# A change to a kernel

A Trainium2 kernel in raw Bass. Each change is traced through the code before it is run; then its result is given, and at the end why.

## The inputs

From the reference program:

~~~python
kernel_name = 'mk_early_fusion_embed_d1_tok_img256_r4_ea58ef'
~~~

The reference program's inputs, by name, type and shape:

~~~text
x: float32 [2, 64, 64, 64]
x_txt: int32 [2, 512]
fside_BS_continuous_positions: float32 [2, 512]
L0_tok_qkv_w: float32 [192, 64]
L0_tok_qkv_b: float32 [192]
L0_tok_proj_w: float32 [64, 64]
L0_tok_proj_b: float32 [64]
L0_txt_emb: float32 [64, 64]
L0_txt_locality_shapes: float32 [64, 4]
L0_txt_w1: float32 [128, 64, 7]
L0_txt_b1: float32 [128]
L0_txt_w2: float32 [64, 128, 5]
L0_txt_b2: float32 [64]
L0_txt_w3: float32 [1, 64, 3]
L0_txt_b3: float32 [1]
L0_txt_multiscale_widths: float32 [4]
L0_txt_scale_weights: float32 [4]
L0_attn_ln1_g: float32 [2, 64]
L0_attn_ln1_b: float32 [2, 64]
L0_attn_w_qkv: float32 [2, 64, 192]
L0_attn_w_out: float32 [2, 64, 64]
L0_attn_b_out: float32 [2, 64]
L0_attn_res_w: float32 [2, 8, 1, 33, 1]
L0_attn_ln2_g: float32 [2, 64]
L0_attn_ln2_b: float32 [2, 64]
L0_attn_w1: float32 [2, 64, 128]
L0_attn_b1: float32 [2, 128]
L0_attn_w2: float32 [2, 128, 64]
L0_attn_b2: float32 [2, 64]
L0_ffn_gate_w: float32 [64, 16]
L0_ffn_gate_b: float32 [16]
L0_ffn_w1: float32 [16, 64, 128]
L0_ffn_w2: float32 [16, 64, 128]
L0_ffn_w3: float32 [16, 128, 64]
~~~

## The kernel

This version passes the check below. Parts that the changes do not touch are left out, as marked.

~~~python
from contextlib import ExitStack
import numpy as np
import concourse.bass as bass
from concourse import mybir
F32 = mybir.dt.float32
I32 = mybir.dt.int32
ALU = mybir.AluOpType
ACT = mybir.ActivationFunctionType
AX = mybir.AxisListType
P = 128
B = 2
C = 64
NH = 8
HD = C // NH
IMG = 64
WIN = 8
NT_IMG = IMG * IMG // P
S_TXT = 512
NT = NT_IMG + S_TXT // P
N_TOK = NT * P
M = 64
GROUP = N_TOK // M
CHUNK = 512
NCH = N_TOK // CHUNK
# ... lines 25 to 30 stand in the diff
    def add(self, name, rows, array):
        array = np.asarray(array)
        self.at[name] = (rows, self.width, array.shape[1])
        self.parts.append((rows, self.width, array))
        self.width += array.shape[1]
    def array(self):
        out = np.zeros((P, self.width), np.float32)
        for (r0, r1), at, a in self.parts:
            out[r0:r1, at:at + a.shape[1]] = a
        return out
    def view(self, tile, name):
        (r0, r1), at, w = self.at[name]
        return tile[r0:r1, at:at + w]
def wait_alone(eng, sem, value, passed):
    eng.wait_ge(sem, value)
    eng.sem_inc(passed, 1)
class Steps:
    def __init__(self, eng, sem):
        self.eng, self.sem, self.base, self.n = eng, sem, 0, 0
# ... lines 50 to 52 left out
    def hold(self):
        self.eng.wait_ge(self.sem, self.base + self.n)
# ... lines 55 to 57 left out
    def leave(self, turns):
        assert self.n == self.per, (self.n, self.per)
        base, n = self.outer
        self.base, self.n = base, n + turns * self.per
def image_attention(nc, ctx, ps, x, wa, cols, h_img):
    NROW = IMG // WIN
    NW = NROW * WIN
    SCALE = float(HD) ** -0.5
    HP = NH // 2
    sb = lambda n, s: ctx.enter_context(nc.sbuf_tensor(n, s, F32))
    sem = lambda n: ctx.enter_context(nc.semaphore(n))
    x_in = sb("x_in", [P, 2, TPC, B, C])
    xT = sb("xT", [P, NROW, CHUNK])
    qT = sb("qT", [P, NROW, CHUNK])
    kT = sb("kT", [P, NROW, CHUNK])
    rope_a = sb("rope_a", [P, 2, CHUNK])
    rope_b = sb("rope_b", [P, 2, CHUNK])
    W = lambda n: cols.view(wa, n)
    ident = W("ident")
# ... lines 77 to 84 left out
    with nc.Block() as block:
        @block.sync
        def _(sp):
            with sp.Fori(0, NROW // 2) as i:
                for u in range(2):
                    sp.wait_ge(s_xu, 2 * i + u + 1)
                    for b in range(B):
                        rows = x[b].rearrange("(i u t y) x c -> i u (y x) t c", u=2, t=TPC, y=2)
                        sp.dma_start(x_in[:, u, :, b, :], rows[i, u]).then_inc(s_x[u], 16)
        @block.tensor
        def _(pe):
            pe.sem_inc(s_xu, 2)
            pe.sem_inc(s_ra, 4)
            with pe.Fori(0, NROW // 2) as i:
                for u in range(2):
# ... lines 100 to 105 left out
                    pe.sem_inc(s_xu, 1)
                    pe.wait_ge(s_xT, 2 * i + u + 1)
                    pe.wait_ge(s_ra, 4 * (2 * i + u) + 4)
                    chunk = xT[:, :, :].rearrange("p (i u) n -> p i u n", u=2)[:, i, u]
                    for n, name in enumerate(("wq", "wq_pair", "wk", "wk_pair")):
                        pe.matmul(ps[:, 1 + n, :], W(name), chunk, start=True, stop=True).then_inc(s_qk, 1)
        @block.scalar
        def _(act):
            with act.Fori(0, NROW // 2) as i:
                for u in range(2):
                    act.wait_ge(s_tr, 2 * i + u + 1)
                    out = xT[:, :, :].rearrange("p (i u) (w y x) -> p i u y w x", u=2, y=WIN, x=WIN)[:, i, u]
                    for y in range(WIN):
                        ins = act.activation(out[:, y], ps[:, 0, y * IMG:(y + 1) * IMG].rearrange(
                            "p (w x) -> p w x", x=WIN), ACT.Copy)
                    ins.then_inc(s_xT, 1)
        @block.vector
        def _(dve):
            dve.sem_inc(s_rd, 1)
            with dve.Fori(0, NROW // 2) as i:
                for u in range(2):
                    for n in range(4):
                        dve.wait_ge(s_qk, 4 * (2 * i + u) + n + 1)
                        if n == 0:
                            dve.wait_ge(s_rd, 2 * i + u + 1)
                        out = (rope_a, rope_b)[n % 2][:, n // 2, :].rearrange("p (w n) -> p w n", w=WIN)
                        dve.scalar_tensor_tensor(
                            out=out, in0=ps[:, 1 + n, :].rearrange("p (w n) -> p w n", w=WIN),
                            scalar=W("bias")[:, n:n + 1], in1=over_windows(("cos", "sin")[n % 2]),
                            op0=ALU.add, op1=ALU.mult).then_inc(s_ra, 1)
        @block.gpsimd
        def _(pool):
            with pool.Fori(0, NROW // 2) as i:
                for u in range(2):
                    pool.wait_ge(s_ra, 4 * (2 * i + u) + 8)
                    for n, dst in enumerate((qT, kT)):
# ... lines 142 to 162 stand in the diff
    s_mx = sem("window_max")
    s_sub = sem("window_sub")
    s_e = sem("window_exp")
    s_pt = sem("window_probsT")
    s_ptc = sem("window_probsT_copied")
    s_pv = sem("window_pv")
    s_iv = sem("window_inverse")
    s_at = sem("window_att")
    s_ot = sem("window_attT")
    s_otc = sem("window_attT_copied")
    s_pr = sem("window_projected")
# ... lines 174 to 226 stand in the diff
            dve.wait_ge(s_init, 1)
            for hp in range(2):
# ... lines 229 to 288 stand in the diff
                        p0 = b * C + y * WIN
                        sp.dma_start(dst[r, y], proj[p0:p0 + WIN, r]).then_inc(s_out, 16)
            sp.wait_ge(s_out, 16 * B * WIN * NROW)
def text_field(nc, ctx, ps, bytes_rep, positions_rep, wt, cols, hh):
    TT = S_TXT // P
    TILES = B * TT
    E = C + 4
    TWO_PI = 6.283185
    K1, K2, K3 = 7, 5, 3
    sb = lambda n, s, d=F32: ctx.enter_context(nc.sbuf_tensor(n, s, d))
    sem = lambda n: ctx.enter_context(nc.semaphore(n))
    W = lambda n: cols.view(wt, n)
    byte = sb("byte", [C, B, S_TXT], I32)
    pos = sb("pos", [P, B, S_TXT])
    onehot = sb("onehot", [C, B, S_TXT + K1 - 1])
    conv1 = sb("conv1", [P, B, S_TXT + K2 - 1])
    conv2 = sb("conv2", [C, B, S_TXT + K3 - 1])
# ... lines 306 to 315 left out
    turns = sb("turns", [P, 2, NS, S_TXT])
    env = sb("envelope", [P, TT, B, NS, S_TXT])
    wave = sb("wave", [P, TT, B, NS, S_TXT])
    packet = turns
# ... lines 320 to 332 left out
    s_a = sem("turns_shifted")
# ... lines 334 to 342 left out
    with nc.Block() as block:
        @block.sync
        def _(sp):
            sp.dma_start(byte[:, :, :], bytes_rep).then_inc(s_in, 16)
            sp.dma_start(pos[:, :, :], positions_rep).then_inc(s_in, 16)
        @block.vector
        def _(dve):
# ... lines 350 to 357 left out
            for half in range(2):
                dve.wait_ge(s_ga, half + 1)
# ... lines 360 to 395 left out
            wide = amp_scale[:].rearrange("p (t c) -> p t c", c=1).broadcast_to([P, TILES, C])
# ... lines 397 to 494 left out
    at = np.linspace(0.0, 1.0, S_TXT, dtype=np.float32).reshape(-1, P).T
# ... lines 496 to 501 left out
        sb = lambda n, s: ctx.enter_context(nc.sbuf_tensor(f"{name}_{n}", s, F32))
# ... lines 503 to 507 left out
        sem = lambda n: ctx.enter_context(nc.semaphore(f"{name}_{n}"))
# ... lines 509 to 552 left out
class Layer:
    HP = NH // 2
    V1 = HD + 1
    VP = 2 * HD + 1
    ITERS = 6
    U = 3
    def __init__(self, nc, ctx, ps, hh, weights, cols):
        self.nc, self.ctx, self.ps, self.hh = nc, ctx, ps, hh
        self.W = lambda n: cols.view(weights, n)
        self.y = self.sb("y", [P, NT, B, C])
        self.sems = {}
    def sb(self, n, s, ctx=None):
        return (ctx or self.ctx).enter_context(self.nc.sbuf_tensor(n, s, F32))
    def sem(self, name):
        if name not in self.sems:
            self.sems[name] = self.ctx.enter_context(self.nc.semaphore(name))
        return self.sems[name]
# ... lines 570 to 577 left out
    s_y = ctx.enter_context(nc.semaphore("y_ready"))
# ... lines 579 to 586 left out
    nc, ps, W, U = L.nc, L.ps, L.W, L.U
    sem = L.sem
    s_n, s_nu, s_t, s_xT, s_xu, s_v, s_vc = (sem("norm1_" + n) for n in (
        "ready", "used", "transposed", "xT_ready", "xT_copied", "values", "values_copied"))
    at = lambda i, u: NCH * turn + U * i + u
# ... lines 592 to 644 left out
def landmarks(L, turn, xnT, ql_diag, kl_diag, X, XT, Z, ZT):
    nc, ps, W, sem = L.nc, L.ps, L.W, L.sem
    G = B * NH
    SCALE = float(HD) ** -0.5
    s_s, s_pr, s_b, s_at, s_e, s_tr, s_tc, s_mx, s_ar, s_m2 = (sem("lm_" + n) for n in (
        "dve", "projected", "diag", "scores", "exp", "transposed", "copied", "max", "all_max", "inputs"))
# ... lines 651 to 655 left out
        mx = L.sb("lm_max", [M, G], stage)
# ... lines 657 to 659 left out
        inv = L.sb("lm_inv", [M, 1], stage)
# ... lines 661 to 717 left out
                wait_alone(pool, s_mx, 2 * turn + 2, L.sem("waits_passed"))
# ... lines 719 to 730 left out
                wait_alone(pe, s_b, turn + 1, L.sem("waits_passed"))
# ... lines 732 to 735 left out
                wait_alone(pe, s_mx, 2 * turn + 1, L.sem("waits_passed"))
# ... lines 737 to 740 left out
def pseudo_inverse(L, turn, X, XT, Z, ZT):
    nc, ps, W, sem = L.nc, L.ps, L.W, L.sem
    G = B * NH
    s_p = sem("pinv_product")
    s_c = sem("pinv_copied")
    with ExitStack() as stage:
        A = L.sb("XZ", [M, G, M], stage)
        T = L.sb("pinv_T", [M, 2, G, M], stage)
        eye = W("ident")[0:M, 0:M].rearrange("p (g n) -> p g n", g=1).broadcast_to([M, NH, M])
        at = lambda i, k: 4 * (L.ITERS * turn + i) + k
        half = lambda b: slice(b * NH, (b + 1) * NH)
        bank = lambda b: ps[0:M, b, :].rearrange("p (g n) -> p g n", n=M)
        with nc.Block() as block:
            @block.tensor
            def _(pe):
                with pe.Fori(0, L.ITERS) as i:
                    def product(k, lhsT, rhs, banks=0, last=True):
                        for g in range(G):
                            ins = pe.matmul(ps[0:M, banks + g // NH, g % NH * M:(g % NH + 1) * M], lhsT(g), rhs(g),
                                            start=True, stop=True)
                        if last:
                            ins.then_inc(s_p, 1)
                    wait_alone(pe, s_c, at(i, 0) + 1, L.sem("waits_passed"))
                    product(0, lambda g: XT[:, g], lambda g: Z[:, g])
                    wait_alone(pe, s_c, at(i, 1) + 1, L.sem("waits_passed"))
                    product(1, lambda g: A[:, g], lambda g: T[:, 0, g])
                    wait_alone(pe, s_c, at(i, 2) + 1, L.sem("waits_passed"))
                    product(2, lambda g: A[:, g], lambda g: T[:, 1, g])
                    wait_alone(pe, s_c, at(i, 3) + 1, L.sem("waits_passed"))
# ... lines 770 to 788 left out
def landmark_values(L, turn, xnT, V, ql_diag, O):
    nc, ps, W, sem = L.nc, L.ps, L.W, L.sem
    HP, VP, G = L.HP, L.VP, B * L.HP
    s_kp, s_kc, s_s, s_cm, s_nm, s_e, s_al, s_t, s_tc, s_td, s_pv, s_o, s_i = (sem("lv_" + n) for n in (
        "k_projected", "k_copied", "scores", "chunk_max", "new_max", "exp", "alpha", "transposed", "copied_act",
        "copied_dve", "pv", "summed", "init"))
    with ExitStack() as stage:
        kT = L.sb("lv_kT", [C, B, CHUNK], stage)
        pr = L.sb("lv_probs", [P, B, HP, CHUNK], stage)
        prT = L.sb("lv_probsT", [P, B, HP, TPC, P], stage)
        cm = L.sb("lv_chunk_max", [P, B, HP], stage)
        mx = L.sb("lv_max", [P, B, HP], stage)
# ... lines 801 to 804 left out
        with nc.Block() as block:
            @block.tensor
            def _(pe):
                with pe.Fori(0, NCH) as c:
                    for b in range(B):
                        wait_alone(pe, s_o, n(c, 0) + 1, L.sem("waits_passed"))
                        chunk = xnT[:, :].rearrange("p (c n) -> p c n", n=CHUNK)[:, c]
# ... lines 812 to 839 left out
                wait_alone(dve, s_i, (B * NCH + 1) * turn + 1, L.sem("waits_passed"))
# ... lines 841 to 871 left out
            def _(act):
                with act.Fori(0, NCH) as c:
# ... lines 874 to 876 left out
                    for b in range(B):
# ... lines 878 to 881 left out
                        act.activation(al[:, b], dl[:, b], ACT.Exp).then_inc(s_al, 1)
                    for b in range(B):
                        for p in range(HP):
                            act.wait_ge(s_t, HP * n(c, b) + p + 1)
                            if p % 2 == 0:
                                act.activation(prT[:, b, p], ps[:, 4 * b + p, :].rearrange(
                                    "p (t n) -> p t n", n=P), ACT.Copy).then_inc(s_tc, 1)
def landmark_weights(L, turn, O, ZT, w_diag):
    nc, ps, W, sem = L.nc, L.ps, L.W, L.sem
    HP, V1, G = L.HP, L.V1, B * L.HP
    s_i, s_o, s_p, s_d = (sem("lw_" + n) for n in ("init", "o_ready", "product", "diag"))
    with ExitStack() as stage:
        inv = L.sb("lw_inv", [P, G], stage)
        On = L.sb("lw_o", [P, G, HD], stage)
        O0 = L.sb("lw_o0", [M, 2, G, HD], stage)
        with nc.Block() as block:
            @block.vector
            def _(dve):
# ... lines 900 to 905 left out
                for q in range(2):
                    rows = slice(q * M, (q + 1) * M)
                    st.tick(dve.memset(w_diag[rows, :, :, q, HD:V1], 1.0))
                    wide = inv[rows].rearrange("p (g e) -> p g e", e=1).broadcast_to([M, G, HD])
# ... lines 910 to 921 left out
            def _(pe):
                wait_alone(pe, s_i, 8 * turn + 8, L.sem("waits_passed"))
                for q in range(2):
                    for g in range(G):
                        b, p = divmod(g, HP)
                        ins = pe.matmul(ps[0:M, q, g * HD:(g + 1) * HD], ZT[:, b * NH + 2 * p + q], O0[:, q, g],
                                        start=True, stop=True)
                ins.then_inc(s_p, 1)
def value_convolution(L, turn, V, res):
    nc, ps, W, sem = L.nc, L.ps, L.W, L.sem
# ... lines 932 to 934 left out
    before = W("band_before").rearrange("p (h n) -> p h n", h=NH)
    after = W("band_after").rearrange("p (h n) -> p h n", h=NH)
    with nc.Block() as block:
        @block.tensor
        def _(pe):
            for n in range(NU):
                h, b = divmod(n, B)
                p, q = divmod(h, 2)
                vals = V[:, :, b, p, q * HD:(q + 1) * HD]
                if n >= 8:
                    pe.wait_ge(s_cc, NU * turn + n - 7)
                out = ps[:, n % 8, 0:NT * HD].rearrange("p (t d) -> p t d", d=HD)
                pe.matmul(out, near[:, h], vals[:, 1:NT + 1], start=True, stop=False)
                pe.matmul(out, before[:, h], vals[:, 0:NT], start=False, stop=False)
                pe.matmul(out, after[:, h], vals[:, 2:NT + 2], start=False, stop=True).then_inc(s_c, 1)
        def copy(eng, fn, parity):
            for n in range(NU):
                h, b = divmod(n, B)
                eng.wait_ge(s_c, NU * turn + n + 1)
                fn(res[:, :, b, h * HD:(h + 1) * HD], ps[:, n % 8, 0:NT * HD].rearrange(
                    "p (t d) -> p t d", d=HD)).then_inc(s_cc, 1)
        @block.vector
        def _(dve):
            copy(dve, dve.tensor_copy, 0)
def attend(L, turn, xnT, kl_diag, w_diag, res, y):
    nc, ps, W, sem = L.nc, L.ps, L.W, L.sem
    HP, V1 = L.HP, L.V1
    s_qp, s_qc, s_s, s_mx, s_sub, s_e, s_t, s_tc, s_pv, s_iv, s_a, s_ar, s_ot, s_otc, s_pr, s_y, s_b = (
# ... lines 963 to 1047 stand in the diff
                with pool.Fori(0, NCH) as c:
                    rows = y[:, :, :, :].rearrange("p (c t) b e -> p c t b e", t=TPC)[:, c]
# ... lines 1050 to 1070 stand in the diff
        "ready", "transposed", "xT_ready", "hidden", "gelu", "out", "bias_added", "y"))
    at = lambda i, u: NCH * turn + U * i + u
    with ExitStack() as stage:
        xn = L.sb("ff_xn", [P, U, TPC, B, C], stage)
        xs = L.sb("ff_xs", [P, U, CHUNK], stage)
        hd = L.sb("ff_hidden", [P, U, B, CHUNK], stage)
        with nc.Block() as block:
            @block.gpsimd
            def _(pool):
                wide = W("b2").rearrange("p (t b c) -> p t b c", t=1, b=1).broadcast_to([P, TPC, B, C])
                with pool.Fori(0, NCH // U) as i:
                    for u in range(U):
                        pool.tensor_tensor(chunk_of(y, i, u), chunk_of(y, i, u), wide, ALU.add).then_inc(s_b, 1)
            @block.vector
            def _(dve):
                with dve.Fori(0, NCH // U) as i:
                    for u in range(U):
                        normed(dve, norm, xn[:, u], i, u).then_inc(s_n, 1)
                    for u in range(U):
                        dve.wait_ge(s_o, at(i, u) + 1)
                        dve.wait_ge(s_b, at(i, u) + 1)
                        dve.tensor_tensor(chunk_of(y, i, u), chunk_of(y, i, u), ps[:, 6 + u % 2, :].rearrange(
                            "p (t b c) -> p t b c", t=TPC, b=B), ALU.add).then_inc(s_y, 1)
            @block.tensor
            def _(pe):
                with pe.Fori(0, NCH // U) as i:
                    for u in range(U):
                        pe.wait_ge(s_n, at(i, u) + 1)
                        for t in range(TPC):
                            ins = pe.transpose(ps[:, u, t * P:(t + 1) * P],
                                               xn[:, u, t].rearrange("p b c -> p (b c)"), W("ident"))
                        ins.then_inc(s_t, 1)
                    for u in range(U):
                        pe.wait_ge(s_x, at(i, u) + 1)
                        for b in range(B):
                            k = B * u + b
                            bank = (3, 4, 5)[k % 3]
                            if k >= 3:
                                pe.wait_ge(s_g, B * at(i, 0) + k - 2)
                            pe.matmul(ps[:, bank, :], W(f"w1_{b}"), xs[:, u], start=True, stop=True).then_inc(s_h, 1)
                    for u in range(U):
                        pe.wait_ge(s_g, B * at(i, u) + B)
                        if u == 2:
                            pe.wait_ge(s_y, at(i, 0) + 1)
# ... lines 1115 to 1119 left out
                    pe.wait_ge(s_y, at(i, 0) + U)
            @block.scalar
            def _(act):
                with act.Fori(0, NCH // U) as i:
                    for u in range(U):
                        act.wait_ge(s_t, at(i, u) + 1)
                        act.activation(xs[:, u], ps[:, u, :], ACT.Identity, bias=W("ln2_b"),
                                       scale=W("ln2_g")).then_inc(s_x, 1)
                    for u in range(U):
                        for b in range(B):
                            k = B * u + b
                            act.wait_ge(s_h, B * at(i, 0) + k + 1)
                            act.activation(hd[:, u, b], ps[:, (3, 4, 5)[k % 3], :], ACT.Gelu,
                                           bias=W("b1")).then_inc(s_g, 1)
def attention_layer(L, turn, norm):
    y, HP = L.y, L.HP
    with ExitStack() as stage:
        norm.run(y, 1 + 2 * turn)
        xnT = L.sb("xnT", [P, N_TOK], stage)
        V_padded = L.sb("V", [P, NT + 2, B, HP, L.VP], stage)
        V = V_padded[:, 1:NT + 1]
        w_diag = L.sb("w_diag", [P, B, HP, 2, L.V1], stage)
        kl_diag = L.sb("kl_diag", [C, B, NH, M], stage)
        res = L.sb("res", [P, NT, B, C], stage)
        project_values(L, turn, norm, xnT, V, V_padded)
        with ExitStack() as inner:
            X, XT, Z, ZT = (L.sb(n, [M, B * NH, M], inner) for n in ("X", "XT", "Z", "ZT"))
# ... lines 1147 to 1156 left out
NE = 16
HID = 128
TOP = 2
def route(nc, ctx, ps, norm, xT, gate, W):
    U = Layer.U
    sem = lambda n: ctx.enter_context(nc.semaphore("route_" + n))
    s_n, s_nu, s_t, s_x, s_xu, s_l, s_lg = map(sem, ("ready", "used", "transposed", "xT_ready", "xT_copied",
                                                    "logits", "logits_copied"))
    s_d, s_e = sem("dve"), sem("exp")
    with ExitStack() as stage:
        sb = lambda n, s: stage.enter_context(nc.sbuf_tensor("rt_" + n, s, F32))
# ... lines 1168 to 1174 left out
        with nc.Block() as block:
            @block.vector
            def _(dve):
# ... lines 1178 to 1193 left out
                wide = lambda k: small[:, k].rearrange("p (n e) -> p n e", e=1).broadcast_to([P, NT * B, NE])
# ... lines 1195 to 1252 left out
def experts(nc, ctx, ps, xT, gate, w1, w2, w3, hh):
    sem = lambda n: ctx.enter_context(nc.semaphore("moe_" + n))
# ... lines 1255 to 1257 left out
    sb = lambda n, s: ctx.enter_context(nc.sbuf_tensor("moe_" + n, s, F32))
# ... lines 1259 to 1263 left out
    unit = lambda e, c, b: B * NCH * e + B * c + b
# ... lines 1265 to 1364 left out
    twice = lambda a: np.tile(np.asarray(a).reshape(-1, 1), (B, 1))
# ... lines 1366 to 1387 left out
    near, before, after = (banded(s).transpose(1, 0, 2) for s in (0, -P, P))
# ... lines 1389 to 1391 left out
def build(nc, x, bytes_rep, positions_rep, w_img, w_txt, w_att, w_moe, w1, w2, w3, h_img, out, cols):
    with ExitStack() as ctx:
        ps = ctx.enter_context(nc.psum_tensor("ps", [P, 8, 512], F32))
        hh = ctx.enter_context(nc.sbuf_tensor("hh", [P, NT, B, C], F32))
        sem = lambda n: ctx.enter_context(nc.semaphore(n))
# ... lines 1397 to 1435 left out
                        wait_alone(sp, s_l, 16 * turn + 16, L.sem("waits_passed"))
# ... lines 1437 to 1463 left out
    pair = np.arange(C) ^ 1
    wq, wk, wv = w[0:C], w[C:2 * C], w[2 * C:3 * C]
# ... lines 1466 to 1471 left out
    c.add("bias_v", all_rows, np.tile(bv, (P, B)))
    c.add("wproj", all_rows, both(i["L0_tok_proj_w"].T))
    c.add("bias_proj", all_rows, np.tile(i["L0_tok_proj_b"], (P, 2)))
    half = HD // 2
# ... lines 1476 to 1509 left out
~~~

## The check

Each version is built for the chip and then run in the instruction-level simulator with its race detector on. The run must end, and the outputs must be finite and agree with the reference within bounds. A version can fail by a data race, a semaphore race, a deadlock, NaN or inf, wrong values, a read of memory that it has not written, or a refusal by the build. The simulator fills memory that was never written with NaN and refuses most reads of bytes that still belong to an earlier tile. The race detector takes semaphore waits and drains, with what follows from them, as order. Queue order serves between TensorE's matmuls and transposes, except in the row-tile case below; on another engine it does not order a compute instruction's write after an earlier compute instruction's read, whatever the distance. It also counts as data races, when nothing orders them, two engines on one PSUM bank and 32-partition quadrant, reads included; two matmuls from different row tiles of one tiling mode into one bank and quadrant; and two Pool instructions in which different Q7 cores both read or both write the same 16 partitions, the cores being counted from each operand's start partition. A wait on an engine's compute instruction covers its earlier compute instructions. Most reads of SBUF or PSUM bytes last written under another tensor's name are refused, padding included.

## Change 1, to the kernel above

~~~diff
--- before.py
+++ after.py
@@ -25,6 +25,22 @@
 TPC = CHUNK // P
 NS = 4
 ROUND = 1.5 * 2.0 ** 23
+def pipelined(eng, n, stages):
+    deepest = max(lag for lag, _ in stages)
+    turns = (deepest + 1) // 2
+    def peeled(h):
+        for lag, emit in stages:
+            if 0 <= h - lag < n:
+                emit(*divmod(h - lag, 2))
+    for h in range(2 * turns):
+        peeled(h)
+    with eng.Fori(0, n // 2 - turns) as i:
+        for lane in range(2):
+            for lag, emit in stages:
+                back, k = divmod(lane - lag, 2)
+                emit(i + turns + back, k)
+    for h in range(n, n + deepest):
+        peeled(h)
 class Columns:
     def __init__(self):
         self.at, self.width, self.parts = {}, 0, []
@@ -142,21 +158,24 @@
                         out = dst[:, :, :].rearrange("p (i u) n -> p i u n", u=2)[:, i, u]
                         ins = pool.tensor_tensor(out, rope_a[:, n], rope_b[:, n], ALU.add)
                     ins.then_inc(s_rd, 1)
-    q_diag = sb("q_diag", [P, 2, B, C])
-    k_diag = sb("k_diag", [P, 2, NH, C])
-    x_twice = sb("x_twice", [P, 2, 2, C])
-    scores = sb("scores", [P, 2, NH * C])
-    probs = sb("probs", [P, 2, NH * C])
-    probsT = sb("probsT", [P, 2, NH * C])
+    q_diag = sb("q_diag", [P, 4, B, C])
+    k_diag = sb("k_diag", [P, 4, NH, C])
+    x_twice = sb("x_twice", [P, 4, 2, C])
+    scores = sb("scores", [P, 4, NH * C])
+    probs = sb("probs", [P, 4, NH * C])
+    probsT = sb("probsT", [P, 4, NH * C])
     V1 = HD + 1
-    v_diag = sb("v_diag", [P, 2, HP, B, 2, V1])
-    row_max = sb("row_max", [P, 2, NH])
-    row_inv = sb("row_inv", [P, 2, NH])
-    att = sb("att", [P, 2, NH, HD])
-    attT = sb("attT", [P, P])
+    v_diag = sb("v_diag", [P, 4, HP, B, 2, V1])
+    row_max = sb("row_max", [P, 4, NH])
+    row_inv = sb("row_inv", [P, 2, 2, NH])
+    att = sb("att", [P, 2, 2, NH, HD])
+    attT = sb("attT", [P, 2, P])
     proj = sb("proj", [P, NROW, WIN, C])
+    warm = sb("warm_exp", [P, 1])
     s_op = sem("window_operands")
+    s_xt = sem("window_x_twice")
     s_opu = sem("window_operands_used")
+    s_vu = sem("window_x_twice_used")
     s_s = sem("window_scores")
     s_v = sem("window_values")
     s_vd = sem("window_v_diag")
@@ -174,53 +193,72 @@
     s_prc = sem("window_projected_copied")
     s_init = sem("window_init")
     s_out = sem("h_img_stored")
-    nturn = NW // 2
-    unit = lambda i, u: 2 * i + u
+    turns = NW // 4
+    pair = lambda i, lane: 2 * i + lane
+    win = lambda i, lane, u: 4 * i + 2 * lane + u
+    def window(t, i, lane, u):
+        v = t[:, :, :].rearrange("p r (w n) -> p (r w) n", n=C).rearrange("p (i k) n -> p i k n", k=4)
+        return v[:, i, 2 * lane + u].rearrange("p (a n) -> p a n", a=1)
     with nc.Block() as block:
         @block.gpsimd
         def _(pool):
             batches = W("batch_of").rearrange("p (b n) -> p b n", n=1).broadcast_to([P, B, C])
             heads = W("head_of").rearrange("p (h n) -> p h n", n=1).broadcast_to([P, NH, C])
-            with pool.Fori(0, nturn) as i:
-                for u in range(2):
-                    win = lambda t: t[:, :, :].rearrange("p r (w n) -> p (r w) n", n=C).rearrange(
-                        "p (i u) n -> p i u n", u=2)[:, i, u]
-                    pool.wait_ge(s_opu, unit(i, u) + 1)
-                    pool.tensor_tensor(q_diag[:, u], win(qT).rearrange("p (a n) -> p a n", a=1).broadcast_to(
-                        [P, B, C]), batches, ALU.mult)
-                    pool.tensor_copy(x_twice[:, u], win(xT).rearrange("p (a n) -> p a n", a=1).broadcast_to([P, 2, C]))
-                    pool.tensor_tensor(k_diag[:, u], win(kT).rearrange("p (a n) -> p a n", a=1).broadcast_to(
-                        [P, NH, C]), heads, ALU.mult).then_inc(s_op, 1)
+            with pool.Fori(0, turns) as i:
+                for lane in range(2):
+                    for u in range(2):
+                        k = 2 * lane + u
+                        pool.wait_ge(s_opu, win(i, lane, u) + 1)
+                        pool.tensor_tensor(q_diag[:, k], window(qT, i, lane, u).broadcast_to([P, B, C]), batches,
+                                           ALU.mult)
+                        pool.tensor_tensor(k_diag[:, k], window(kT, i, lane, u).broadcast_to([P, NH, C]), heads,
+                                           ALU.mult).then_inc(s_op, 1)
         @block.tensor
         def _(pe):
-            pe.sem_inc(s_opu, 2)
+            pe.sem_inc(s_opu, 4)
+            pe.sem_inc(s_vu, 2)
+            pe.sem_inc(s_prc, 2)
             pe.wait_ge(s_init, 2)
-            with pe.Fori(0, nturn) as i:
+            def product(i, lane):
                 for u in range(2):
-                    pe.wait_ge(s_op, unit(i, u) + 1)
-                    pe.matmul(ps[:, u, :], q_diag[:, u].rearrange("p b n -> p (b n)"),
-                              k_diag[:, u].rearrange("p h n -> p (h n)"), start=True, stop=True).then_inc(s_s, 1)
-                    pe.matmul(ps[:, 2 + u, 0:P], x_twice[:, u].rearrange("p a n -> p (a n)"), W("wv"),
-                              start=True, stop=True).then_inc(s_v, 1)
+                    k = 2 * lane + u
+                    pe.wait_ge(s_op, win(i, lane, u) + 1)
+                    pe.matmul(ps[:, k, :], q_diag[:, k].rearrange("p b n -> p (b n)"),
+                              k_diag[:, k].rearrange("p h n -> p (h n)"), start=True, stop=True).then_inc(s_s, 1)
+            def values(i, lane):
+                pe.wait_ge(s_xt, win(i, lane, 0) + 2)
                 for u in range(2):
-                    pe.wait_ge(s_v, unit(i, u) + 1)
-                    pe.sem_inc(s_opu, 1)
-                    pe.wait_ge(s_e, unit(i, u) + 1)
+                    ins = pe.matmul(ps[:, 4 + lane, u * P:(u + 1) * P],
+                                    x_twice[:, 2 * lane + u].rearrange("p a n -> p (a n)"), W("wv"),
+                                    start=True, stop=True)
+                ins.then_inc(s_v, 1)
+            def transposes(i, lane):
+                for u in range(2):
+                    k = 2 * lane + u
+                    pe.wait_ge(s_e, win(i, lane, u) + 1)
                     for n in range(HP):
-                        ins = pe.transpose(ps[:, u, n * P:(n + 1) * P], probs[:, u, n * P:(n + 1) * P], ident)
+                        ins = pe.transpose(ps[:, k, n * P:(n + 1) * P], probs[:, k, n * P:(n + 1) * P], ident)
                     ins.then_inc(s_pt, 1)
+            def outputs(i, lane):
+                pe.wait_ge(s_vd, pair(i, lane) + 1)
+                pe.wait_ge(s_prc, pair(i, lane) + 1)
                 for u in range(2):
-                    pe.wait_ge(s_vd, unit(i, u) + 1)
-                    pe.wait_ge(s_ptc, unit(i, u) + 1)
+                    k = 2 * lane + u
+                    pe.wait_ge(s_ptc, win(i, lane, u) + 1)
                     for n in range(HP):
-                        ins = pe.matmul(ps[:, 4 + u, n * 4 * V1:(n + 1) * 4 * V1], probsT[:, u, n * P:(n + 1) * P],
-                                        v_diag[:, u, n].rearrange("p b h e -> p (b h e)"), start=True, stop=True)
-                    ins.then_inc(s_pv, 1)
-                pe.wait_ge(s_at, 2 * i + 2)
-                pe.transpose(ps[:, 6, 0:P], att[:, :].rearrange("p u h d -> p (u h d)"), ident).then_inc(s_ot, 1)
-                pe.wait_ge(s_otc, i + 1)
-                pe.matmul(ps[:, 7, 0:P], attT[:], W("wproj"), start=True, stop=True).then_inc(s_pr, 1)
-                pe.wait_ge(s_prc, i + 1)
+                        ins = pe.matmul(ps[:, 6 + lane, (u * HP + n) * 4 * V1:(u * HP + n + 1) * 4 * V1],
+                                        probsT[:, k, n * P:(n + 1) * P],
+                                        v_diag[:, k, n].rearrange("p b h e -> p (b h e)"), start=True, stop=True)
+                ins.then_inc(s_pv, 1)
+            def turned(i, lane):
+                pe.wait_ge(s_at, pair(i, lane) + 1)
+                pe.transpose(ps[:, 6 + lane, 3 * P:4 * P], att[:, lane].rearrange("p u h d -> p (u h d)"),
+                             ident).then_inc(s_ot, 1)
+            def projected(i, lane):
+                pe.wait_ge(s_otc, pair(i, lane) + 1)
+                pe.matmul(ps[:, 6 + lane, 0:P], attT[:, lane], W("wproj"), start=True, stop=True).then_inc(s_pr, 1)
+            pipelined(pe, 2 * turns, [(1, transposes), (0, product), (2, turned), (1, outputs), (0, values),
+                                      (2, projected)])
         @block.vector
         def _(dve):
             dve.memset(v_diag[:], 0.0).then_inc(s_init, 1)
@@ -229,60 +267,79 @@
                 ins = dve.memset(v_diag[hp * C:(hp + 1) * C, :, :, :, hp, HD:V1], 1.0)
             ins.then_inc(s_init, 1)
             dve.wait_ge(s_init, 2)
-            bias_v = W("bias_v").rearrange("p (b n e h d) -> p b n e h d", b=B, n=HP, e=1, h=2)
-            with dve.Fori(0, nturn) as i:
+            bias_v = W("bias_v").rearrange("p (b n h d) -> p b n h d", b=B, n=HP, h=2)
+            def softmax(i, lane):
+                s3 = lambda k: ps[:, k, :].rearrange("p (h n) -> p h n", h=NH)
                 for u in range(2):
-                    dve.wait_ge(s_s, unit(i, u) + 1)
-                    s3 = ps[:, u, :].rearrange("p (h n) -> p h n", h=NH)
-                    dve.tensor_reduce(row_max[:, u], s3, AX.X, ALU.max).then_inc(s_mx, 1)
+                    dve.wait_ge(s_s, win(i, lane, u) + 1)
+                    dve.sem_inc(s_opu, 1)
+                    k = 2 * lane + u
+                    dve.tensor_reduce(row_max[:, k], s3(k), AX.X, ALU.max).then_inc(s_mx, 1)
                 for u in range(2):
-                    dve.wait_ge(s_v, unit(i, u) + 1)
+                    dve.wait_ge(s_mx, win(i, lane, u) + 1)
+                    k = 2 * lane + u
+                    wide = row_max[:, k].rearrange("p (h n) -> p h n", n=1).broadcast_to([P, NH, C])
+                    dve.tensor_tensor(scores[:, k].rearrange("p (h n) -> p h n", h=NH), s3(k), wide,
+                                      ALU.subtract).then_inc(s_sub, 1)
+            def values(i, lane):
+                dve.wait_ge(s_v, pair(i, lane) + 1)
+                dve.sem_inc(s_vu, 1)
+                for u in range(2):
                     for hp in range(2):
                         rows = slice(hp * C, (hp + 1) * C)
-                        src = ps[rows, 2 + u, 0:P].rearrange("p (b n h d) -> p b n h d", b=B, n=HP, h=2)
-                        ins = dve.tensor_tensor(v_diag[rows, u, :, :, hp, 0:HD].rearrange("p n b d -> p b n d"),
-                                                src[:, :, :, hp], bias_v[rows, :, :, 0, hp], ALU.add)
-                    ins.then_inc(s_vd, 1)
-                for u in range(2):
-                    s3 = ps[:, u, :].rearrange("p (h n) -> p h n", h=NH)
-                    dve.wait_ge(s_mx, unit(i, u) + 1)
-                    mx = row_max[:, u].rearrange("p (h n) -> p h n", n=1).broadcast_to([P, NH, C])
-                    dve.tensor_tensor(scores[:, u].rearrange("p (h n) -> p h n", h=NH), s3, mx,
-                                      ALU.subtract).then_inc(s_sub, 1)
-                for u in range(2):
-                    dve.wait_ge(s_pv, unit(i, u) + 1)
-                    out = ps[:, 4 + u, 0:HP * 4 * V1].rearrange("p (n b h e) -> p n b h e", n=HP, b=B, h=2)
-                    for b in range(B):
-                        rows = slice(b * C, (b + 1) * C)
-                        ins = dve.reciprocal(row_inv[rows, u].rearrange("p (n h) -> p n h", h=2), out[rows, :, b, :, HD])
-                    ins.then_inc(s_iv, 1)
-                for u in range(2):
-                    dve.wait_ge(s_iv, unit(i, u) + 1)
-                    out = ps[:, 4 + u, 0:HP * 4 * V1].rearrange("p (n b h e) -> p n b h e", n=HP, b=B, h=2)
-                    for b in range(B):
-                        rows = slice(b * C, (b + 1) * C)
-                        inv = row_inv[rows, u].rearrange("p (n h e) -> p n h e", h=2, e=1).broadcast_to([C, HP, 2, HD])
-                        ins = dve.tensor_tensor(att[rows, u].rearrange("p (n h) d -> p n h d", h=2),
-                                                out[rows, :, b, :, 0:HD], inv, ALU.mult)
-                    ins.then_inc(s_at, 1)
-                dve.wait_ge(s_pr, i + 1)
-                dst = proj[:, :, :, :].rearrange("p r w c -> p (r w c)").rearrange("p (i n) -> p i n", n=2 * C)
-                dve.tensor_tensor(dst[:, i], ps[:, 7, 0:P], W("bias_proj"), ALU.add).then_inc(s_prc, 1)
+                        src = ps[rows, 4 + lane, u * P:(u + 1) * P].rearrange("p (b n h d) -> p b n h d", b=B, n=HP, h=2)
+                        ins = dve.tensor_tensor(
+                            v_diag[rows, 2 * lane + u, :, :, hp, 0:HD].rearrange("p n b d -> p b n d"),
+                            src[:, :, :, hp], bias_v[rows, :, :, hp], ALU.add)
+                ins.then_inc(s_vd, 1)
+            def normalise(i, lane):
+                dve.wait_ge(s_pv, pair(i, lane) + 1)
+                out = ps[:, 6 + lane, 0:2 * HP * 4 * V1].rearrange("p (n b h e) -> p n b h e", n=2 * HP, b=B, h=2)
+                for b in range(B):
+                    rows = slice(b * C, (b + 1) * C)
+                    ins = dve.reciprocal(row_inv[rows, lane].rearrange("p u (n h) -> p (u n) h", h=2),
+                                         out[rows, :, b, :, HD])
+                ins.then_inc(s_iv, 1)
+                dve.wait_ge(s_iv, pair(i, lane) + 1)
+                for b in range(B):
+                    rows = slice(b * C, (b + 1) * C)
+                    inv = row_inv[rows, lane].rearrange("p u (n h e) -> p (u n) h e", h=2, e=1)
+                    ins = dve.tensor_tensor(att[rows, lane].rearrange("p u (n h) d -> p (u n) h d", h=2),
+                                            out[rows, :, b, :, 0:HD], inv.broadcast_to([C, 2 * HP, 2, HD]), ALU.mult)
+                ins.then_inc(s_at, 1)
+            def projected(i, lane):
+                dve.wait_ge(s_pr, pair(i, lane) + 1)
+                dst = proj[:, :, :, :].rearrange("p r w c -> p (r w c)").rearrange("p (i k n) -> p i k n", k=2, n=2 * C)
+                dve.tensor_tensor(dst[:, i, lane], ps[:, 6 + lane, 0:P], W("bias_proj"), ALU.add).then_inc(s_prc, 1)
+            pipelined(dve, 2 * turns, [(0, softmax), (1, normalise), (0, values), (2, projected)])
         @block.scalar
         def _(act):
-            with act.Fori(0, nturn) as i:
+            act.activation(warm[:], ident[:, 0:1], ACT.Exp)
+            def twice(i, lane):
                 for u in range(2):
-                    act.wait_ge(s_sub, unit(i, u) + 1)
-                    act.activation(probs[:, u], scores[:, u], ACT.Exp, scale=SCALE).then_inc(s_e, 1)
+                    k = 2 * lane + u
+                    if u == 0:
+                        act.wait_ge(s_vu, pair(i, lane) + 1)
+                    act.activation(x_twice[:, k], window(xT, i, lane, u).broadcast_to([P, 2, C]),
+                                   ACT.Copy).then_inc(s_xt, 1)
+            def exponentials(i, lane):
                 for u in range(2):
-                    act.wait_ge(s_pt, unit(i, u) + 1)
-                    act.activation(probsT[:, u], ps[:, u, :], ACT.Copy).then_inc(s_ptc, 1)
-                act.wait_ge(s_ot, i + 1)
-                act.activation(attT[:], ps[:, 6, 0:P], ACT.Copy).then_inc(s_otc, 1)
+                    k = 2 * lane + u
+                    act.wait_ge(s_sub, win(i, lane, u) + 1)
+                    act.activation(probs[:, k], scores[:, k], ACT.Exp, scale=SCALE).then_inc(s_e, 1)
+            def probabilities(i, lane):
+                for u in range(2):
+                    k = 2 * lane + u
+                    act.wait_ge(s_pt, win(i, lane, u) + 1)
+                    act.activation(probsT[:, k], ps[:, k, :], ACT.Copy).then_inc(s_ptc, 1)
+            def turned(i, lane):
+                act.wait_ge(s_ot, pair(i, lane) + 1)
+                act.activation(attT[:, lane], ps[:, 6 + lane, 3 * P:4 * P], ACT.Copy).then_inc(s_otc, 1)
+            pipelined(act, 2 * turns, [(1, probabilities), (0, twice), (2, turned), (0, exponentials)])
         @block.sync
         def _(sp):
             with sp.Fori(0, NROW) as r:
-                sp.wait_ge(s_prc, (r + 1) * (WIN // 2))
+                sp.wait_ge(s_prc, (r + 1) * (WIN // 2) + 2)
                 for b in range(B):
                     dst = h_img[b].rearrange("(r y w x) c -> r y x w c", r=NROW, y=WIN, w=WIN)
                     for y in range(WIN):
@@ -963,85 +1020,86 @@
         sem("at_" + n) for n in ("q_projected", "q_copied", "scores", "max", "sub", "exp", "transposed", "copied",
                                  "pv", "inverse", "normalised", "with_res", "outT", "outT_copied", "projected", "y",
                                  "bias_added"))
-    H = TPC // 2
     with ExitStack() as stage:
-        qT = L.sb("at_qT", [C, B, CHUNK], stage)
+        qT = L.sb("at_qT", [C, 2, B, P], stage)
         sc = L.sb("at_scores", [P, 4, NH * M], stage)
         prT = L.sb("at_probsT", [P, 4, HP, P], stage)
         mx = L.sb("at_max", [P, 4, NH], stage)
         inv = L.sb("at_inv", [P, 2, B * NH], stage)
         o = L.sb("at_out", [P, 2, B, NH, HD], stage)
         oT = L.sb("at_outT", [P, 2, P], stage)
-        n = lambda c, half, k: 4 * H * (NCH * turn + c) + 4 * half + k
-        m = lambda c, half, t: 2 * H * (NCH * turn + c) + 2 * half + t
+        m = lambda i, lane: NT * turn + 2 * i + lane
+        n = lambda i, lane, b: B * (NT * turn + 2 * i + lane) + b
+        tile = lambda a, i, lane: a[:, :, :, :].rearrange("p (i k) b e -> p i k b e", k=2)[:, i, lane]
         with nc.Block() as block:
             @block.tensor
             def _(pe):
-                with pe.Fori(0, NCH) as c:
-                    chunk = xnT[:, :].rearrange("p (c n) -> p c n", n=CHUNK)[:, c]
-                    for b in range(B):
-                        pe.matmul(ps[0:C, b, :], W(f"wq{b}"), chunk, start=True, stop=True).then_inc(s_qp, 1)
-                    for half in range(H):
-                        pe.wait_ge(s_qc, B * (NCH * turn + c) + B)
-                        for k in range(4):
-                            t, b = divmod(k, B)
-                            tok = (2 * half + t) * P
-                            pe.matmul(ps[:, k, :], qT[:, b, tok:tok + P],
-                                      kl_diag[:, b].rearrange("p h m -> p (h m)"), start=True, stop=True).then_inc(s_s, 1)
-                        for k in range(4):
-                            pe.wait_ge(s_e, n(c, half, k) + 1)
-                            for p in range(HP):
-                                ins = pe.transpose(ps[:, k, p * P:(p + 1) * P], sc[:, k, p * P:(p + 1) * P], W("ident"))
-                            ins.then_inc(s_t, 1)
-                        for k in range(4):
-                            t, b = divmod(k, B)
-                            pe.wait_ge(s_tc, n(c, half, k) + 1)
-                            for p in range(HP):
-                                ins = pe.matmul(ps[:, 4 + t, (b * HP + p) * 2 * V1:(b * HP + p + 1) * 2 * V1], prT[:, k, p],
-                                                w_diag[:, b, p].rearrange("p q e -> p (q e)"), start=True, stop=True)
-                            ins.then_inc(s_pv, 1)
-                        for t in range(2):
-                            pe.wait_ge(s_ar, m(c, half, t) + 1)
-                            pe.transpose(ps[:, 6 + t, 0:P], o[:, t].rearrange("p b h d -> p (b h d)"),
-                                         W("ident")).then_inc(s_ot, 1)
-                        for t in range(2):
-                            pe.wait_ge(s_otc, m(c, half, t) + 1)
-                            pe.matmul(ps[:, 6 + t, 0:P], oT[:, t], W("w_out"), start=True, stop=True).then_inc(s_pr, 1)
-                        pe.wait_ge(s_y, m(c, half, 0) + 2)
+                def queries(i, lane):
+                    wait_alone(pe, s_y, m(i, lane) + 4 * turn + 1, sem("waits_passed"))
+                    toks = xnT[:, :].rearrange("p (i k n) -> p i k n", k=2, n=P)[:, i, lane]
+                    for b in range(B):
+                        ins = pe.matmul(ps[0:C, 6 + lane, b * P:(b + 1) * P], W(f"wq{b}"), toks, start=True, stop=True)
+                    ins.then_inc(s_qp, 1)
+                def product(i, lane):
+                    pe.wait_ge(s_qc, m(i, lane) + 1)
+                    for b in range(B):
+                        pe.matmul(ps[:, 2 * lane + b, :], qT[:, lane, b], kl_diag[:, b].rearrange("p h m -> p (h m)"),
+                                  start=True, stop=True).then_inc(s_s, 1)
+                def transposes(i, lane):
+                    for b in range(B):
+                        k = 2 * lane + b
+                        pe.wait_ge(s_e, n(i, lane, b) + 1)
+                        for p in range(HP):
+                            ins = pe.transpose(ps[:, k, p * P:(p + 1) * P], sc[:, k, p * P:(p + 1) * P], W("ident"))
+                        ins.then_inc(s_t, 1)
+                def outputs(i, lane):
+                    for b in range(B):
+                        pe.wait_ge(s_tc, n(i, lane, b) + 1)
+                        for p in range(HP):
+                            at = (b * HP + p) * 2 * V1
+                            ins = pe.matmul(ps[:, 4 + lane, at:at + 2 * V1], prT[:, 2 * lane + b, p],
+                                            w_diag[:, b, p].rearrange("p q e -> p (q e)"), start=True, stop=True)
+                    ins.then_inc(s_pv, 1)
+                def turned(i, lane):
+                    pe.wait_ge(s_ar, m(i, lane) + 1)
+                    pe.transpose(ps[:, 6 + lane, 2 * P:3 * P], o[:, lane].rearrange("p b h d -> p (b h d)"),
+                                 W("ident")).then_inc(s_ot, 1)
+                def projected(i, lane):
+                    pe.wait_ge(s_otc, m(i, lane) + 1)
+                    pe.matmul(ps[:, 6 + lane, 3 * P:4 * P], oT[:, lane], W("w_out"), start=True,
+                              stop=True).then_inc(s_pr, 1)
+                pe.sem_inc(s_y, 4)
+                pipelined(pe, NT, [(2, transposes), (1, product), (3, turned), (2, outputs), (0, queries),
+                                   (3, projected)])
             @block.vector
             def _(dve):
+                def softmax(i, lane):
+                    s3 = lambda b: ps[:, 2 * lane + b, :].rearrange("p (h m) -> p h m", h=NH)
+                    for b in range(B):
+                        dve.wait_ge(s_s, n(i, lane, b) + 1)
+                        dve.tensor_reduce(mx[:, 2 * lane + b], s3(b), AX.X, ALU.max).then_inc(s_mx, 1)
+                    for b in range(B):
+                        dve.wait_ge(s_mx, n(i, lane, b) + 1)
+                        wide = mx[:, 2 * lane + b].rearrange("p (h m) -> p h m", m=1).broadcast_to([P, NH, M])
+                        dve.tensor_tensor(sc[:, 2 * lane + b].rearrange("p (h m) -> p h m", h=NH), s3(b), wide,
+                                          ALU.subtract).then_inc(s_sub, 1)
+                def normalise(i, lane):
+                    pv = ps[:, 4 + lane, 0:B * NH * V1].rearrange("p (g e) -> p g e", e=V1)
+                    dve.wait_ge(s_pv, m(i, lane) + 1)
+                    dve.reciprocal(inv[:, lane], pv[:, :, HD]).then_inc(s_iv, 1)
+                    dve.wait_ge(s_iv, m(i, lane) + 1)
+                    wide = inv[:, lane].rearrange("p (g e) -> p g e", e=1).broadcast_to([P, B * NH, HD])
+                    dve.tensor_tensor(o[:, lane].rearrange("p b h d -> p (b h) d"), pv[:, :, 0:HD], wide,
+                                      ALU.mult).then_inc(s_a, 1)
+                    dve.wait_ge(s_a, m(i, lane) + 1)
+                    both_b = o[:, lane].rearrange("p b h d -> p b (h d)")
+                    dve.tensor_tensor(both_b, both_b, tile(res, i, lane), ALU.add).then_inc(s_ar, 1)
+                def projected(i, lane):
+                    dve.wait_ge(s_pr, m(i, lane) + 1)
+                    dve.tensor_tensor(tile(y, i, lane), tile(y, i, lane), ps[:, 6 + lane, 3 * P:4 * P].rearrange(
+                        "p (b e) -> p b e", b=B), ALU.add).then_inc(s_y, 1)
                 wait_alone(dve, s_b, NCH * turn + NCH, L.sem("waits_passed"))
-                with dve.Fori(0, NCH) as c:
-                    tile = lambda a, half, t: a[:, :, :, :].rearrange(
-                        "p (c t) b e -> p c t b e", t=TPC)[:, c, 2 * half + t]
-                    for half in range(H):
-                        s3 = lambda k: ps[:, k, :].rearrange("p (h m) -> p h m", h=NH)
-                        for k in range(4):
-                            dve.wait_ge(s_s, n(c, half, k) + 1)
-                            dve.tensor_reduce(mx[:, k], s3(k), AX.X, ALU.max).then_inc(s_mx, 1)
-                        for k in range(4):
-                            dve.wait_ge(s_mx, n(c, half, k) + 1)
-                            wide = mx[:, k].rearrange("p (h m) -> p h m", m=1).broadcast_to([P, NH, M])
-                            dve.tensor_tensor(sc[:, k].rearrange("p (h m) -> p h m", h=NH), s3(k), wide,
-                                              ALU.subtract).then_inc(s_sub, 1)
-                        pv = lambda t: ps[:, 4 + t, 0:B * NH * V1].rearrange("p (g e) -> p g e", e=V1)
-                        for t in range(2):
-                            dve.wait_ge(s_pv, n(c, half, 2 * t) + 2)
-                            dve.reciprocal(inv[:, t], pv(t)[:, :, HD]).then_inc(s_iv, 1)
-                        for t in range(2):
-                            dve.wait_ge(s_iv, m(c, half, t) + 1)
-                            wide = inv[:, t].rearrange("p (g e) -> p g e", e=1).broadcast_to([P, B * NH, HD])
-                            dve.tensor_tensor(o[:, t].rearrange("p b h d -> p (b h) d"), pv(t)[:, :, 0:HD], wide,
-                                              ALU.mult).then_inc(s_a, 1)
-                        for t in range(2):
-                            dve.wait_ge(s_a, m(c, half, t) + 1)
-                            dve.tensor_tensor(o[:, t].rearrange("p b h d -> p b (h d)"),
-                                              o[:, t].rearrange("p b h d -> p b (h d)"), tile(res, half, t),
-                                              ALU.add).then_inc(s_ar, 1)
-                        for t in range(2):
-                            dve.wait_ge(s_pr, m(c, half, t) + 1)
-                            dve.tensor_tensor(tile(y, half, t), tile(y, half, t), ps[:, 6 + t, 0:P].rearrange(
-                                "p (b e) -> p b e", b=B), ALU.add).then_inc(s_y, 1)
+                pipelined(dve, NT, [(1, softmax), (2, normalise), (3, projected)])
             @block.gpsimd
             def _(pool):
                 wide = W("b_out").rearrange("p (t b c) -> p t b c", t=1, b=1).broadcast_to([P, TPC, B, C])
@@ -1050,21 +1108,25 @@
                     pool.tensor_tensor(rows, rows, wide, ALU.add).then_inc(s_b, 1)
             @block.scalar
             def _(act):
-                with act.Fori(0, NCH) as c:
-                    for b in range(B):
-                        act.wait_ge(s_qp, B * (NCH * turn + c) + b + 1)
-                        act.activation(qT[:, b], ps[0:C, b, :], ACT.Copy).then_inc(s_qc, 1)
-                    for half in range(H):
-                        for k in range(4):
-                            act.wait_ge(s_sub, n(c, half, k) + 1)
-                            act.activation(sc[:, k], sc[:, k], ACT.Exp).then_inc(s_e, 1)
-                        for k in range(4):
-                            act.wait_ge(s_t, n(c, half, k) + 1)
-                            act.activation(prT[:, k], ps[:, k, :].rearrange("p (h n) -> p h n", n=P),
-                                           ACT.Copy).then_inc(s_tc, 1)
-                        for t in range(2):
-                            act.wait_ge(s_ot, m(c, half, t) + 1)
-                            act.activation(oT[:, t], ps[:, 6 + t, 0:P], ACT.Copy).then_inc(s_otc, 1)
+                def queries(i, lane):
+                    act.wait_ge(s_qp, m(i, lane) + 1)
+                    act.activation(qT[:, lane], ps[0:C, 6 + lane, 0:B * P].rearrange("p (b n) -> p b n", b=B),
+                                   ACT.Copy).then_inc(s_qc, 1)
+                def exponentials(i, lane):
+                    for b in range(B):
+                        k = 2 * lane + b
+                        act.wait_ge(s_sub, n(i, lane, b) + 1)
+                        act.activation(sc[:, k], sc[:, k], ACT.Exp).then_inc(s_e, 1)
+                def probabilities(i, lane):
+                    for b in range(B):
+                        k = 2 * lane + b
+                        act.wait_ge(s_t, n(i, lane, b) + 1)
+                        act.activation(prT[:, k], ps[:, k, :].rearrange("p (h n) -> p h n", n=P),
+                                       ACT.Copy).then_inc(s_tc, 1)
+                def turned(i, lane):
+                    act.wait_ge(s_ot, m(i, lane) + 1)
+                    act.activation(oT[:, lane], ps[:, 6 + lane, 2 * P:3 * P], ACT.Copy).then_inc(s_otc, 1)
+                pipelined(act, NT, [(2, probabilities), (3, turned), (1, exponentials), (0, queries)])
 def feed_forward(L, turn, norm, y):
     nc, ps, W, sem, U = L.nc, L.ps, L.W, L.sem, L.U
     s_n, s_t, s_x, s_h, s_g, s_o, s_b, s_y = (sem("ff_" + n) for n in (
~~~

### Trace

1. Hunks in the diff's order.
- `pipelined(eng, n, stages)`: new helper with a peeled prologue, a `Fori` over two lanes, and a peeled epilogue.
- Window buffers: q_diag, k_diag, x_twice, scores, probs, probsT, v_diag and row_max go from 2 slots to 4. row_inv, att and attT become per lane. `warm` is new, as are semaphores s_xt and s_vu.
- Window block: Pool drops x_twice, and ACT writes it. Banks: scores `2*lane+u` (0-3), values `4+lane`, and outputs, transpose and projection on `6+lane`. s_opu starts at 4, s_vu at 2, s_prc at 2. SP waits for `(r+1)*4+2`.
- `attend`: tiles of 128 tokens, qT `[C,2,B,P]`, `m` and `n` renumbered, s_y seeded with 4 per turn. Banks 0-3, `4+lane`, and `6+lane` (queries 0:256, transpose 256:384, projection 384:512).
- `attend` ACT: four stages.

2. Does the helper visit every index once? Window: n = 32, deepest = 2, `turns = 3 // 2 = 1`. The prologue is h = 0, 1; `Fori(0, 15)` gives h = 2..31; the epilogue is h = 32, 33. Lane 0 lag 1 gives `divmod(-1, 2)` = (-1, 1), pair 2(i+1-1)+1 = 2i+1 = h-1. Attend: n = 36, deepest = 3, turns = 2. The prologue is 0..3, `Fori(0, 16)` covers 4..35, and the epilogue 36..38. Lane 0 lag 3 gives (-2, 1), 2i+1 = h-3 for h = 2i+4. Every stage gets 0..n-1.

3. Window operands. Pool waits `s_opu >= win+1`. Windows 0-3 pass on PE's 4. Window 4 needs 5, DVE's first `sem_inc(s_opu, 1)`, issued after `wait_ge(s_s, 1)`, which is the completion of the matmul that read slot 0. DVE can only increment after PE's seed, since its s_s wait needs PE matmuls issued later, so no wait mixes sources. `window` splits 64 windows as `(i k)`, k = 4: i = 15, lane 1, u 1 is window 63.

4. x_twice. ACT waits `s_vu >= pair+1` at u = 0. Pair 2 needs 3, which is DVE's increment after `s_v >= 1`, so PE has read pair 0's slots. The increment precedes DVE's reads of bank 4: can PE values(2) overwrite bank 4 under them? At iteration h = 1 PE outputs(0) waits `s_vd >= 1`, the end of DVE values(0), and values(2) is issued at h = 2. It is outputs' wait that protects the bank. `wait_ge(s_xt, win+2)` counts two per pair, 64 in all. xT was written in an earlier block.

5. Banks 0-3 in the window. product(h) overwrites what ACT probabilities(h-2) read; PE outputs(h-2), at iteration h-1, waited for both s_ptc. transposes(h-1) wait s_e, which follows s_sub, DVE's last read of that bank. Here, where each access takes all 128 partitions, two engines may be active at once only in different banks.

6. Bank 6+lane in the window. outputs fill 8*36 = 288 columns; normalise reads them before s_at; the transpose goes to 384:512 after s_at; ACT reads it before s_otc; projection writes 0:128 after s_otc; DVE reads before s_prc. outputs(p) waits `s_prc >= p+1`, i.e. 2 + (p-1) increments, so pairs 0..p-2 are done. For p = 0 and 1 the seed serves. All matmuls have `start=True` and `stop=True` with no accumulation between them, so cleared bits harm nothing.

7. SBUF write-after-read in the window. row_max and scores for pair h: DVE waits s_s(h), which covers PE transposes(h-2), which waited s_e(h-2). probs: covered through s_sub and s_s by PE's earlier transposes. probsT(p): s_pt(p) comes from iteration p+1, after outputs(p-2) at p-1. v_diag(h): s_v(h) covers outputs(h-2). att and row_inv(p): s_pv(p), iteration p+1, follows turned(p-2) at p, which waited s_at(p-2). attT(p): s_ot(p) at p+2 follows projected(p-2) at p. All have a semaphore path.

8. Can the window block deadlock? Iteration h. PE: transposes(h-1) needs ACT's exponentials of h-1; product(h) needs Pool, freed by DVE softmax(h-2). turned(h-2) needs DVE iteration h-1. outputs(h-1) needs ACT probabilities(h-1), first in ACT's list, and s_prc from projected(h-3). values(h) needs ACT twice(h), before ACT's turned. projected(h-2) needs ACT turned(h-2), before exponentials. DVE takes softmax, normalise, values, projected in PE's order. No cycle.

9. Shapes. out is `p n b h e` with n = 8; `p u (n h) d -> p (u n) h d` merges because u's stride 64 is 4*16. DVE operands of one instruction share start partition 0 or 64. v_diag's zeros and ones reach all four slots, and both PE and DVE wait `s_init` 2. `ps[:, 6+lane]` is read by ACT and DVE only, and x_twice's copy is SBUF to SBUF on ACT. `warm` reads one ident column and is never read.

10. Storage: SP waits 6 for r = 0 (2 + 4 pairs) and 34 for r = 7 (2 + 32). Row r is pairs 4r..4r+3, matching `dst[:, i, lane]`.

11. Attend, bank 6+lane. Iteration h on PE: transposes(h-2), product(h-1), turned(h-3), outputs(h-2), queries(h), projected(h-3). queries(h) writes the bank last used by projected(h-4). Its wait is 36t+h+4t+1 = 40t+h+1. At the turn's start s_y is 40t, then +4; meeting it for h = 4 takes one projection, pair 0, and for h = 35 projections 0..31. That is exactly h-4. Does turned(h-3) overwrite queries(h-1), in the same bank? product(h-1), just before it, waits `s_qc` of h-1, the end of ACT's read. Closed. Turn 1 starts at 40 and repeats this.

12. Attend, other buffers. product(h-1) reuses banks of h-3, whose s_tc outputs(h-3) waited for at h-1. Bank 4+lane: outputs(p) at p+2 follows turned(p-2) at p+1, which waited s_ar(p-2). qT(h): s_qp(h) follows product(h-2). sc and mx(p): s_s(p), iteration p+1, follows transposes(p-2) at p. prT, o, inv and oT close as in step 7. Counts: m has 36 per turn for s_qp, s_qc, s_pv, s_iv, s_a, s_ar, s_ot, s_otc and s_pr; n has 72 for s_s, s_mx, s_sub, s_e, s_t and s_tc. Each increment sits inside the matching loop.

13. Attend deadlock. product(h-1) needs ACT queries(h-1), last of ACT iteration h-1, whose own wait is PE's queries(h-1). ACT exponentials(h-1) needs DVE softmax(h-1) after PE product(h-1). queries(h) needs DVE projected(h-4) from iteration h-1. projected(h-3) needs ACT turned(h-3), which precedes ACT's exponentials. No cycle.

14. Space. The window stage grows by about 21 KiB. Its printed buffers come to roughly 136 KiB with hh, against 208 KiB usable in the Trainium skill's SBUF page; the weight tile's width is left out, so no exact total. The text stage's env and wave alone are 128 KiB. attend's qT shrinks from 4 KiB to 2 KiB. Two more semaphores are added; the full count cannot be formed.

15. Weighing: no fault found. The riskiest access is queries(h) together with turned(h-3) in banks 6 and 7, closed by the s_y wait and by `pe.wait_ge(s_qc, m(i, lane) + 1)`. Next is the early `sem_inc(s_vu, 1)`, closed by `pe.wait_ge(s_vd, ...)`. What remains is unseen space, semaphore or register limits. The forecast is a pass.

Verdict before the run: it passes the check (chance of passing: 88 in 100).

### Result

The version passed the check.

## Why change 1 passed

A near version deadlocked:

~~~text
DeadlockException: Deadlock detected!
simulate(): machine quiescent with 10 timeline(s) still parked — deadlock:
  Core 0: PE waits for DVE, DVE waits for PE.
  The program has branches, so an instruction said to be still to come may never run.
  Core 0: PE is stuck at I-3293 (EventSemaphore, just before kernel.py:1041): at_y (Sem214) is 2 and must be >= 3. DVE I-3606 (TensorTensor, kernel.py:1099) would add 1, but comes 8 instructions after I-3590, where DVE is stuck; 6 more instructions would add to it.
[cut]
~~~

From that version to this one:

~~~diff
--- before.py
+++ after.py
@@ -1036,5 +1036,5 @@
             def _(pe):
                 def queries(i, lane):
-                    wait_alone(pe, s_y, m(i, lane) + 2 * turn + 1, sem("waits_passed"))
+                    wait_alone(pe, s_y, m(i, lane) + 4 * turn + 1, sem("waits_passed"))
                     toks = xnT[:, :].rearrange("p (i k n) -> p i k n", k=2, n=P)[:, i, lane]
                     for b in range(B):
@@ -1069,5 +1069,5 @@
                     pe.matmul(ps[:, 6 + lane, 3 * P:4 * P], oT[:, lane], W("w_out"), start=True,
                               stop=True).then_inc(s_pr, 1)
-                pe.sem_inc(s_y, 2)
+                pe.sem_inc(s_y, 4)
                 pipelined(pe, NT, [(2, transposes), (1, product), (3, turned), (2, outputs), (0, queries),
                                    (3, projected)])
~~~

The easiest place to break is bank `6 + lane` in `attend`, which holds `queries`, the transpose of `o` and the projection. PE issues `queries(h)` before `projected(h-3)`, so its wait may demand no projection later than pair h-4.

The line `wait_alone(pe, s_y, m(i, lane) + 4 * turn + 1, ...)` with `pe.sem_inc(s_y, 4)` demands pairs 0 to h-4. That is also the last projection in the bank `queries(h)` overwrites. `queries(2)` and `queries(3)` pass on the seed and need no projection: `pe.wait_ge(s_qc, m(i, lane) + 1)` in `product` already covered ACT's reads of `queries(0)` and `queries(1)`. The same wait stands before `turned(h-3)` reuses the bank of `queries(h-1)`.

With a seed of 2, `queries(2)` needs 3, hence pair 0's projection, which PE issues only at h = 3. The message says this: `at_y (Sem214) is 2 and must be >= 3`. DVE I-3606, the add into `y`, comes after I-3590. Likely I-3590 waits on `s_s` in `softmax(2)`, which needs `product(2)` at h = 3 on PE. The rule comes from the code's issue order and the message.

The trace in hindsight. The forecast was right. Step 11 decided it, counting `s_y` against pair h-4 and closing the shared bank with `s_qc`; step 13 placed `projected(h-4)` in DVE's iteration h-1.

Step 14 is false in two figures. "grows by about 21 KiB": the printed buffers grow by 20,740 bytes, 20.3 KiB. "roughly 136 KiB with hh": they sum to 137,732 bytes, 134.5 KiB, before any padding. Neither carries the verdict.

Steps 14 and 15 also left doubts on unseen widths and on semaphore and register limits; the pass settles that the build accepts them. It settles nothing about the chip.

To carry over. When stages of a software pipeline are issued at different lags, check that each seeded wait asks only for work issued earlier in the waiting engine's own order, and that it or another wait already passed still covers the last user of any PSUM bank overwritten behind it.
